# A change to a kernel

A Trainium2 kernel in raw Bass for eight cores. Each change is traced through the code before it is run; then its result is given, and at the end why.

## The inputs

From the reference program:

~~~python
kernel_name = 'mk_sandwich_d1_jaxref_4096_9d2f96'
def setup_inputs(seed: int = 0):
    np.random.seed(seed)
    _w = jnp.asarray
    def _L0_attn_setup():
        import jax, jax.numpy as jnp
        import numpy as np
        B, S, HID = (1, 2048, 4096)
        H, HK, D = (32, 8, 128)
        L = D // 4
        key = jax.random.key(seed)
        ks = jax.random.split(key, 7)
        s = 0.02
        return {'hidden_states': jax.random.normal(ks[0], (B, S, HID), jnp.float32), 'Wq': jax.random.normal(ks[1], (H * D, HID), jnp.float32) * s, 'Wk_down': jax.random.normal(ks[2], (HK * L, HID), jnp.float32) * s, 'Wv_down': jax.random.normal(ks[3], (HK * L, HID), jnp.float32) * s, 'Wk_up': jax.random.normal(ks[4], (HK * D, HK * L), jnp.float32) * s, 'Wv_up': jax.random.normal(ks[5], (HK * D, HK * L), jnp.float32) * s, 'Wo': jax.random.normal(ks[6], (HID, H * D), jnp.float32) * s}
    _L0_attn_in = _L0_attn_setup()
    def _L0_ffn_setup():
        import jax, jax.numpy as jnp
        import numpy as np
        N_EXPERTS = 28
        TOP_K = 2
        RANK = 8
        LORA_ALPHA = 16
        SCALING = LORA_ALPHA / RANK
        TEMP = 1.0
        key = jax.random.key(seed)
        ks = jax.random.split(key, 5)
        B, S, D_IN, D_OUT = (4, 2048, 4096, 4096)
        x = jax.random.normal(ks[0], (B, S, D_IN), dtype=jnp.float32)
        base_W = jax.random.normal(ks[1], (D_OUT, D_IN), dtype=jnp.float32) * (1.0 / np.sqrt(D_IN))
        gate_W = jax.random.normal(ks[2], (N_EXPERTS, D_IN), dtype=jnp.float32) * (1.0 / np.sqrt(D_IN))
        lora_A = jax.random.normal(ks[3], (N_EXPERTS, RANK, D_IN), dtype=jnp.float32) * (1.0 / np.sqrt(D_IN))
        lora_B = jax.random.normal(ks[4], (N_EXPERTS, D_OUT, RANK), dtype=jnp.float32) * 0.01
        return {'x': x, 'base_W': base_W, 'gate_W': gate_W, 'lora_A': lora_A, 'lora_B': lora_B}
    _L0_ffn_in = _L0_ffn_setup()
    _d = {
        "L0_attn_hidden_states": _L0_attn_in["hidden_states"],
        "L0_attn_Wq": _L0_attn_in["Wq"],
        "L0_attn_Wk_down": _L0_attn_in["Wk_down"],
        "L0_attn_Wv_down": _L0_attn_in["Wv_down"],
        "L0_attn_Wk_up": _L0_attn_in["Wk_up"],
        "L0_attn_Wv_up": _L0_attn_in["Wv_up"],
        "L0_attn_Wo": _L0_attn_in["Wo"],
        "L0_ffn_base_W": _L0_ffn_in["base_W"],
        "L0_ffn_gate_W": _L0_ffn_in["gate_W"],
        "L0_ffn_lora_A": _L0_ffn_in["lora_A"],
        "L0_ffn_lora_B": _L0_ffn_in["lora_B"],
    }
    _x0 = _d["L0_attn_hidden_states"]
    _d["L0_attn_hidden_states"] = jax.random.normal(jax.random.fold_in(jax.random.key(seed), 1), (2, 4096, 4096), dtype=_x0.dtype)
    del _x0
    return _d
~~~

## The kernel

This version passes the check below. Parts that the changes do not touch are left out, as marked.

~~~python
import math
import numpy as np
import concourse.bass as bass
import concourse.mybir as mybir
from concourse.bass_utils import run_bass_kernel_spmd
F32 = mybir.dt.float32
BF16 = mybir.dt.bfloat16
I32 = mybir.dt.int32
AF = mybir.ActivationFunctionType
AL = mybir.AluOpType
AX = mybir.AxisListType.X
SEQ = 4096
DM = 4096
EPS = 1e-5
SCALE = 1.0 / math.sqrt(128.0)
GSCALE = 2.0
NE = 28
KB = 1024
O_A = 16512
O_B = O_A + 64 * KB
O_C = O_B + 64 * KB
O_D = O_C + 32 * KB
# ... lines 23 to 27 left out
O_WS = O_BST + 384
O_R = O_WS + 1536
class T:
    pass
def tensors(nc):
# ... lines 33 to 54 left out
    A = lambda name, shape, dt, off: nc.alloc_sbuf_tensor_at(name, shape, dt, offset=off)
    t.XT = A("XT", [128, 32 * 1024], BF16, O_A)
    t.XR = [A("XR%d" % i, [128, 4096], BF16, O_A + i * 8 * KB) for i in range(7)]
    t.KF = [A("KF%d" % i, [128, 4096], BF16, O_A + i * 8 * KB) for i in range(2)]
    t.VF = [A("VF%d" % i, [128, 8192], BF16, O_A + (16 + 16 * i) * KB) for i in range(2)]
    t.WUP = A("WUP", [128, 4096], BF16, O_A + 56 * KB)
    t.Y = [A("Y%d" % i, [128, 4096], BF16, O_A + i * 8 * KB) for i in range(8)]
    t.Q = A("Q", [128, 2 * 32 * 512], BF16, O_B)
    t.F = t.Y[0:4] + [A("F%d" % i, [128, 4096], BF16, O_B + (i - 4) * 8 * KB) for i in range(4, 8)]
    t.WQ = [A("WQ0", [128, 4096], BF16, O_C), A("WQ1", [128, 4096], BF16, O_C + 8 * KB),
            A("WQ2", [128, 4096], BF16, O_D + 24 * KB)]
    t.XS = [A("XS%d" % i, [128, 4096], BF16, O_C + (16 + 8 * i) * KB) for i in range(2)]
    t.SQ = [A("SQ%d" % i, [128, 1024], BF16, O_C + (16 + 2 * i) * KB) for i in range(4)]
# ... lines 68 to 74 stand in the diff
    t.OSTB = [A("OSTB%d" % i, [128, 2048], F32, O_A + i * 8 * KB) for i in range(4)] + \
             [A("OSTB%d" % i, [128, 2048], F32, O_D + (i - 4) * 8 * KB) for i in range(4, 8)]
    t.ONES = A("ONES", [128, 128], BF16, O_ONES)
    t.IDENT = A("IDENT", [128, 128], BF16, O_ID)
# ... lines 79 to 88 left out
    t.ROWN = A("ROWN", [128, 1024], F32, O_R)
    t.MROWN = A("MROWN", [128, 1024], F32, O_R + 4 * KB)
    t.RBLK = [A("RBLK%d" % i, [128, 2 * 512], F32, O_R + i * 4 * KB) for i in range(2)]
    t.TMP = [A("TMP%d" % i, [128, 512], F32, O_R + (8 + 2 * i) * KB) for i in range(2)]
    t.IOTI = A("IOTI", [128, 160], I32, O_R + 8 * KB)
# ... lines 94 to 100 stand in the diff
    t.EX = A("EX", [128, 112], F32, O_R + 8 * KB + 448)
    t.MX = A("MX", [128, 32], F32, O_R + 8 * KB + 896)
    t.ZG = A("ZG", [128, 8], F32, O_R + 9 * KB)
    t.HS = [A("HS%d" % i, [128, 224], BF16, O_R + 9 * KB + 64 + 448 * i) for i in range(4)]
# ... lines 105 to 111 stand in the diff
    t.wqq_ld = [S("wqq_ld%d" % i) for i in range(8)]
    t.wq_ld = [S("wq_ld%d" % i) for i in range(3)]
# ... lines 114 to 127 left out
    t.xo_mm = S("xo_mm")
    t.xr_ld = [S("xr_ld%d" % i) for i in range(7)]
# ... lines 130 to 139 stand in the diff
    t.woc_st = [S("woc_st%d" % i) for i in range(8)]
    t.bwc_st = [S("bwc_st%d" % i) for i in range(8)]
# ... lines 142 to 146 left out
    t.xa_ld = S("xa_ld")
    t.lv_rdy, t.ls_rdy, t.lr_rdy = S("lv_rdy"), S("ls_rdy"), S("lr_rdy")
    t.r_rdy = S("r_rdy")
    t.yn_rdy, t.x1_rdy = S("yn_rdy"), S("x1_rdy")
    t.x1_st = [S("x1_st%d" % i) for i in range(4)]
    t.ut_ld = [S("ut_ld0"), S("ut_ld1")]
    t.bm_ld = [S("bm_ld0"), S("bm_ld1")]
    t.h_mm, t.gx_rdy, t.ge_rdy = S("h_mm"), S("gx_rdy"), S("ge_rdy")
    t.hs_rdy, t.hst_mm, t.hst_ev = S("hs_rdy"), S("hst_mm"), S("hst_ev")
    t.f_mm, t.f_ev = S("f_mm"), S("f_ev")
    t.fn_rdy, t.out_rdy = S("fn_rdy"), S("out_rdy")
    t.x1_ld = [S("x1_ld0"), S("x1_ld1")]
    t.outa_st = [S("outa_st0"), S("outa_st1")]
# ... lines 160 to 199 stand in the diff
def z_plan(half):
    load, out, first = [0] * 4, [], [True] * 4
    units = UNITS[:NU0] if half == 0 else UNITS[NU0:]
    for unit in units:
# ... lines 204 to 218 left out
            if not seen[m[1]]:
                m[3] = seen[m[1]] = True
# ... lines 221 to 227 stand in the diff
        if g < 7:
            items += [("K", g + 1, i) for i in range(4)]
            p = g // 2 + 1
# ... lines 231 to 264 stand in the diff
        stage, oc = p // 16, p % 8
        for q in range(4):
            out.append(("WO" if stage == 0 else "BW", oc * 4 + q))
            if stage == 0 and q == 3:
                freed.append(("y_mm", 4 * (p + 1)))
            else:
                used += 1
                freed.append(("w_mm", used))
            if p in LORA and q == 0:
                out += [("AG", 0), ("AG", 1)]
                used += 1
                freed += [("w_mm", used), ("h_mm", LORA[p] + 1)]
    return out, freed
STREAM, FREED = weight_stream()
TRANS = {}
FIRST = {}
for _n, _e in enumerate(STREAM):
# ... lines 282 to 288 stand in the diff
    g = nc.gpsimd
    g.iota(t.IOTI[:, 0:32], pattern=[[4, 32]], base=0, channel_multiplier=-1)
# ... lines 291 to 315 left out
    for n in range(24):
        if n < 7:
            g.wait_ge(t.xo_mm, n + 1)
# ... lines 319 to 325 left out
        if n == 6:
            g.wait_ge(t.kv_mm, 8)
            g.dma_start(out=t.WUP[:], in_=t.WKUV[:]).then_inc(t.wup_ld, 16)
# ... lines 329 to 335 left out
        g.dma_start(out=t.BMC[oc], in_=t.BM[oc]).then_inc(t.bmc_st, 16)
# ... lines 337 to 343 stand in the diff
        g.dma_start(out=t.XRA[:], in_=t.XOC[tile]).then_inc(t.xa_ld, 16)
    def reload(tile):
        if tile < 2:
            g.wait_ge(t.x1_rdy, 8)
# ... lines 348 to 357 left out
    for tile in range(4):
        residual(tile + 1)
        g.wait_ge(t.x1_rdy, tile + 1)
        g.dma_start(out=t.X1D[tile], in_=t.Y[tile][:]).then_inc(t.x1_st[tile], 16)
# ... lines 362 to 371 left out
def tensor_program(nc, t):
    pe = nc.tensor
    def chunk_sums(k, b):
        w = t.WQ[k % 3] if k < 32 else t.WKV[k - 32]
        for m in range(8):
            grp = m % 4
            mm = pe.matmul(bank(t, b)[grp * 32:(grp + 1) * 32, :], t.ONES[:, 0:32],
                           w[:, m * 512:(m + 1) * 512], start=(m < 4), stop=(m >= 4))
        mm.then_inc(t.cw_mm, 1)
# ... lines 381 to 386 left out
    def squares(c):
        pe.wait_ge(t.sq_rdy, c + 1)
        for e in range(2):
            mm = pe.matmul(bank(t, 6 + e), t.ONES[:], t.SQ[c % 4][:, e * 512:(e + 1) * 512],
                           start=(c == 0), stop=(c == 31))
        mm.then_inc(t.sq_mm, 1)
    pe.wait_ge(t.const_rdy, 1)
    for c in range(32):
# ... lines 395 to 399 left out
        for hd in range(2):
            for e in range(2):
                mm = pe.matmul(bank(t, 2 * hd + e), t.WQ[hd][:, c * 128:(c + 1) * 128],
                               t.XT[:, c * 1024 + e * 512:c * 1024 + (e + 1) * 512],
                               start=(c == 0), stop=(c == 31))
            if c == 31:
                mm.then_inc(t.qm_mm, 1)
        for e in range(2):
            mm = pe.matmul(bank(t, 4 + e), t.ONES[:],
                           t.XT[:, c * 1024 + e * 512:c * 1024 + (e + 1) * 512],
                           start=(c == 0), stop=(c == 31))
        if c == 31:
            mm.then_inc(t.own_mm, 1)
# ... lines 413 to 415 left out
    for hd in range(2, 32):
        b0 = (4, 0, 2)[(hd - 2) % 3]
# ... lines 418 to 422 left out
        for c in range(32):
            for e in range(2):
                mm = pe.matmul(bank(t, b0 + e), t.WQ[hd % 3][:, c * 128:(c + 1) * 128],
                               t.XT[:, c * 1024 + e * 512:c * 1024 + (e + 1) * 512],
                               start=(c == 0), stop=(c == 31))
            if c == 31:
                mm.then_inc(t.qm_mm, 1)
# ... lines 430 to 450 left out
    def own_down(c, e, cg):
        mm = pe.matmul(bank(t, e * 4 + cg), t.WKV[cg][:, c * 128:(c + 1) * 128],
                       t.XT[:, c * 1024 + e * 512:c * 1024 + (e + 1) * 512],
                       start=(c == 0), stop=(c == 31))
        if c == 31:
            mm.then_inc(t.kv_mm, 1)
        return mm
    pe.wait_ge(t.q_ev, 31)
    for c in range(8):
        for e in range(2):
            for cg in range(2):
                own_down(c, e, cg)
    pe.wait_ge(t.q_ev, 33)
    for c in range(8):
        for e in range(2):
            for cg in range(2, 4):
# ... lines 467 to 478 stand in the diff
            if c % 8 == 0:
                pe.wait_ge(t.xr_ld[n % 7], 16 * (n // 7 + 1))
            for cg in range(4):
                if c == 0:
                    pe.wait_ge(t.kv_ev, i * 4 + cg + 1)
                mm = pe.matmul(bank(t, (i % 2) * 4 + cg), t.WKV[cg][:, c * 128:(c + 1) * 128],
                               t.XR[n % 7][:, (c % 8) * 512:(c % 8 + 1) * 512],
                               start=(c == 0), stop=(c == 31))
                if c == 31:
# ... lines 488 to 530 stand in the diff
                    mm = pe.matmul(ps[:, tl * 256:(tl + 1) * 256], t.KCV[:, kc:kc + 128],
                                   t.WUP[:, 2048 + pair * 1024 + a * 256:2048 + pair * 1024 + (a + 1) * 256],
                                   start=(pair == 0), stop=(pair == 1))
# ... lines 534 to 546 stand in the diff
        kind, h, u = ENT[i]
        if kind != "S":
            return
        n, gk, half = h * NU + u, h // 4, 0 if u < NU0 else 1
        if MASKED[u]:
# ... lines 552 to 589 stand in the diff
        pe.wait_ge(t.ut_ld[half], 64)
        for k in range(2):
            wload(n + k)
            for tt in range(4):
                for c in range(16):
                    q = (half * 32 + k * 16 + c) * 512
                    mm = pe.matmul(bank(t, b0 + tt)[:, 0:252], t.Q[:, q + tt * 128:q + (tt + 1) * 128],
                                   t.W[(n + k) % 4][:, c * 252:(c + 1) * 252],
                                   start=(k == 0 and c == 0), stop=(k == 1 and c == 15))
            if k == 0:
                mm.then_inc(t.w_mm, 1)
        mm.then_inc(t.h_mm, 1)
    def gated_rows(half, b0):
        pe.wait_ge(t.hs_rdy, half * 4 + 4)
        for tt in range(4):
            pe.transpose(bank16(t, b0)[:, 512 + tt * 128:512 + (tt + 1) * 128],
                         t.HS[tt][:, 0:128], t.IDENT[:])
            tp = pe.transpose(bank16(t, b0 + 1)[0:96, 512 + tt * 128:512 + (tt + 1) * 128],
                              t.HS[tt][:, 128:224], t.IDENT[:])
        tp.then_inc(t.hst_mm, 1)
    def evicted(p, tt):
        if p == 0:
            pe.wait_ge(t.exp_rdy, 32 * NU)
            return
        if p == 1:
            pe.wait_ge(t.on_rdy, 64)
            return
        if p < 18:
            pe.wait_ge(t.y_ev, (p - 2) * 4 + tt + 1)
        else:
            pe.wait_ge(t.f_ev, (p - 18) * 4 + tt + 1)
        if p - 1 in LORA:
            pe.wait_ge(t.hst_ev, LORA[p - 1] + 1)
    def others_evicted(p):
        if p <= 16:
            pe.wait_ge(t.y_ev, 4 * p)
        else:
            pe.wait_ge(t.f_ev, 4 * (p - 16))
    def product(p, c, tt):
        half = p // 8 % 2
# ... lines 630 to 634 left out
        half, b = p // 8 % 2, (p - 16) % 2
# ... lines 636 to 641 left out
    for p in range(31):
        other = (1 - p % 2) * 4
        for c in range(32):
            if c % 8 == 0:
# ... lines 646 to 651 stand in the diff
                mm = product(p, c, tt)
                if c == 31 and p < 16:
                    mm.then_inc(t.y_mm, 1)
            if c % 8 == 7 and (c < 31 or p >= 16):
                mm.then_inc(t.w_mm, 1)
            if p in LORA and c == 7:
                others_evicted(p)
                lora_rows(LORA[p], FIRST[p, 0] + 1, other)
            if p in LORA and c == 26:
                gated_rows(LORA[p], other)
# ... lines 662 to 664 left out
    for tt in range(4):
# ... lines 666 to 671 left out
def vector_program(nc, t):
# ... lines 673 to 681 left out
    def weight_sums(k, b):
# ... lines 683 to 686 left out
        hi = t.WSH[:, (n % 2) * 256:(n % 2) * 256 + 128]
        lo = t.WSH[:, (n % 2) * 256 + 128:(n % 2) * 256 + 256]
# ... lines 689 to 693 left out
        v.tensor_tensor(lo, t.WSUM[:], hi, AL.subtract).then_inc(t.ws_rdy, 1)
# ... lines 695 to 720 left out
    def q_evict(hd):
        b0 = hd * 2 if hd < 2 else (4, 0, 2)[(hd - 2) % 3]
# ... lines 723 to 778 left out
    for k in range(32):
        cg = k % 4
# ... lines 781 to 796 left out
        for s2 in range(2):
            rows = slice(s2 * 64, s2 * 64 + 64)
            op = v.scalar_tensor_tensor(kcv[pb:pb + 64, 2 * cg + s2, uv // 2, :], mr[rows, :],
                                        t.NCS[rows, 32 + cg:33 + cg], tmp[rows, :], AL.mult, AL.add)
        op.then_inc(t.kv_ev, 1)
    def mask(h, u):
# ... lines 803 to 810 stand in the diff
            if len(grp) == 1:
                op = v.tensor_tensor(buf[:, grp[0]:grp[0] + 32], buf[:, grp[0]:grp[0] + 32], t.TRI[:], AL.mult)
            else:
                step = grp[1] - grp[0]
                two = bass.AP(buf[:].tensor, buf[:].offset + grp[0],
                              [list(buf[:].ap[0]), [step, 2], [1, 32]])
# ... lines 817 to 857 stand in the diff
            tile = half * 4 + tt
            v.wait_ge(t.y_ev, p * 4 + tt + 1)
            v.bn_stats(t.BSTY[:, tile * 48 + oc * 6:tile * 48 + oc * 6 + 6],
                       t.Y[tile][:, oc * 512:(oc + 1) * 512])
    def f_statistics(p, tt):
        half, oc = p // 8 % 2, p % 8
# ... lines 864 to 886 left out
    def y_norm_factors(no, half):
        sm, var = aggregate(no, range(half * 4, half * 4 + 4))
        v.tensor_single_scalar(sm[:, 8:12], var, EPS, AL.add).then_inc(t.lv_rdy, 1)
# ... lines 890 to 892 left out
        v.tensor_tensor(bias, bias, t.MX8[:, half * 4:half * 4 + 4], AL.subtract).then_inc(t.lr_rdy, 1)
    def add_residual(tile):
        v.wait_ge(t.yn_rdy, tile + 1)
        v.wait_ge(t.xa_ld, 16 * (tile + 1))
        for hf in range(2):
            cols = slice(hf * 2048, (hf + 1) * 2048)
            op = v.tensor_tensor(t.Y[tile][:, cols], t.Y[tile][:, cols], t.XRA[:, cols], AL.add)
        op.then_inc(t.x1_rdy, 1)
    def x1_statistics(no, tile):
# ... lines 902 to 906 left out
        if tile % 4 == 3:
# ... lines 908 to 910 left out
            v.tensor_single_scalar(sm[:, 8:12], var, EPS, AL.add)
            v.drain().then_inc(t.lv_rdy, 1)
            v.tensor_single_scalar(t.VE8[:, tile - 3:tile + 1], sm[:, 8:12], EPS, AL.mult)
    def x1_scale(no, half):
        v.wait_ge(t.ls_rdy, no + 1)
        v.reciprocal(t.R8[:, half * 4:half * 4 + 4], group(no)[:, 12:16])
    def gate(half, b0):
        lg = t.LG[:].rearrange("p (t e) -> p t e", t=4, e=NE)
        ex = t.EX[:].rearrange("p (t e) -> p t e", t=4, e=NE)
        mx = t.MX[:].rearrange("p (t e) -> p t e", t=4, e=8)
        v.wait_ge(t.h_mm, half + 1)
        v.drain()
        for tt in range(4):
# ... lines 924 to 926 left out
        for tt in range(4):
            v.max(mx[:, tt, :], lg[:, tt, :])
        v.drain()
        v.tensor_tensor(ex, lg, mx[:, :, 0:1].broadcast_to([128, 4, NE]), AL.subtract).then_inc(t.gx_rdy, 1)
# ... lines 931 to 945 left out
        for tt in range(4):
            gt = ex[:, tt, :].rearrange("p (e o) -> p e o", e=NE, o=1).broadcast_to([128, NE, 8])
            v.tensor_tensor(t.HS[tt][:].rearrange("p (e r) -> p e r", e=NE, r=8),
                            bank(t, b0 + tt)[:, 0:224].rearrange("p (e r) -> p e r", e=NE, r=8),
                            gt, AL.mult).then_inc(t.hs_rdy, 1)
        v.wait_ge(t.hst_mm, half + 1)
        v.tensor_copy(t.HST[:, half * 512:(half + 1) * 512], bank16(t, b0)[:, 512:1024])
        v.tensor_copy(t.HST[0:96, 1024 + half * 512:1024 + (half + 1) * 512],
                      bank16(t, b0 + 1)[0:96, 512:1024]).then_inc(t.hst_ev, 1)
    def inside(p):
        other = (1 - p % 2) * 4
        if p in LORA:
            x1_scale(1 + 2 * LORA[p], LORA[p])
            gate(LORA[p], other)
    def f_norm_factors(no, tiles):
        sm, var = aggregate(no, tiles)
        n = len(tiles)
        v.tensor_tensor(sm[:, 8:8 + n], var, t.VE8[:, tiles[0]:tiles[0] + n], AL.add).then_inc(t.lv_rdy, 1)
    def f_norm_shift(no, tiles):
        bias = shift(no, len(tiles))
        v.tensor_tensor(bias, bias, t.MX8[:, tiles[0]:tiles[0] + len(tiles)], AL.add).then_inc(t.lr_rdy, 1)
    def final(tile, hf):
        cols = slice(hf * 2048, (hf + 1) * 2048)
# ... lines 969 to 981 left out
        v.tensor_tensor(out[:], x[:, cols], t.F[tile][:, cols], AL.add).then_inc(t.out_rdy, 1)
# ... lines 983 to 997 left out
        for tt in range(4):
# ... lines 999 to 1006 left out
        for tt in range(4):
            f_statistics(p, tt)
    for tt in range(4):
        one = [4 + tt]
# ... lines 1011 to 1017 left out
def scalar_program(nc, t):
# ... lines 1019 to 1025 left out
    s.activation(t.ROWN[:], t.ROWN[:], AF.Sqrt).then_inc(t.own_sd, 1)
    for i in range(6):
# ... lines 1028 to 1056 stand in the diff
        for tt in range(4):
            s.wait_ge(t.y_mm, p * 4 + tt + 1)
            s.activation(t.Y[half * 4 + tt][:, oc * 512:(oc + 1) * 512], bank(t, p % 2 * 4 + tt),
                         AF.Identity).then_inc(t.y_ev, 1)
    def f_evict(p, tt):
        half, oc = p // 8 % 2, p % 8
# ... lines 1063 to 1070 left out
    def sd(no, n):
        sm = group(no)
        s.wait_ge(t.lv_rdy, no + 1)
        s.activation(sm[:, 12:12 + n], sm[:, 8:8 + n], AF.Sqrt).then_inc(t.ls_rdy, 1)
    def y_norm(no, tile):
        sm, k = group(no), tile % 4
        s.wait_ge(t.lr_rdy, 1 + tile // 4)
        s.activation(t.Y[tile][:], t.Y[tile][:], AF.Identity, bias=sm[:, 20 + k:21 + k],
                     scale=sm[:, 16 + k:17 + k]).then_inc(t.yn_rdy, 1)
    def f_norm(no, tile):
        sm, k = group(no), tile % 4 if tile < 4 else 0
        s.wait_ge(t.lr_rdy, 3 if tile < 4 else tile)
        for hf in range(2):
            cols = slice(hf * 2048, (hf + 1) * 2048)
            s.activation(t.F[tile][:, cols], t.F[tile][:, cols], AF.Identity, bias=sm[:, 20 + k:21 + k],
                         scale=sm[:, 16 + k:17 + k]).then_inc(t.fn_rdy, 1)
    def inside(p):
        if p in LORA:
            sd(1 + 2 * LORA[p], 4)
            s.wait_ge(t.gx_rdy, LORA[p] + 1)
            s.activation(t.EX[:], t.EX[:], AF.Exp).then_inc(t.ge_rdy, 1)
    for p in range(8):
        y_evict(p)
    sd(0, 4)
# ... lines 1095 to 1104 left out
        for tt in range(4):
# ... lines 1106 to 1110 left out
        for tt in range(4):
            f_evict(p, tt)
    for tt in range(4):
# ... lines 1114 to 1116 left out
def sync_program(nc, t):
    sp = nc.sync
    sp.dma_start(out=t.THR[:], in_=t.THRD[:]).then_inc(t.thr_ld, 16)
    sp.wait_ge(t.mean_rd, 2)
    sp.dma_start(out=t.MXD.rearrange("(o c) -> o c", o=1, c=1024), in_=t.MROWN[0:1, :]).then_inc(t.mx_st, 16)
    for i in range(6):
        sp.wait_ge(t.rm_rdy, i + 1)
        sp.dma_start(out=t.RMD[i].rearrange("k (p t) -> p k t", p=128, t=4),
                     in_=t.SM[:, i * 20 + 12:i * 20 + 20].rearrange("p (k t) -> p k t", k=2, t=4)
                     ).then_inc(t.rm_st[i], 16)
    for i in range(6):
        sp.wait_ge(t.rm_st[i], 16)
        sp.wait_ge(t.kv_ev, 8 if i < 2 else 8 + (i - 1) * 4)
        sp.dma_start(out=t.RBLK[i % 2][:].rearrange("p (k q) -> p k q", k=2, q=512),
                     in_=t.RMD[i].partition_broadcast(128)).then_inc(t.rb_ld[i % 2], 16)
    sp.wait_ge(t.mx_st, 16)
    for e in range(2):
        sp.dma_start(out=t.MX8[e:128:2, :], in_=t.MXD[e * 512:(e + 1) * 512].rearrange("(t p) -> p t", t=8, p=64),
                     allow_slow_non_contiguous=True).then_inc(t.mx_ld, 16)
    def freed(n):
        kind, count = FREED[n]
        if kind == "y_mm":
            sp.wait_ge(t.y_mm, count)
        elif kind == "h_mm":
            sp.wait_ge(t.h_mm, count)
        else:
            sp.wait_ge(t.w_mm, count)
    def lora_b(k):
        if k == 0:
            sp.wait_ge(t.bmc_st, 128)
            sp.wait_ge(t.on_rdy, 64)
        if k >= 2:
            sp.wait_ge(t.f_mm, 4 * (k - 1))
        sp.dma_start(out=t.BMS[k % 2][:], in_=t.BMC[k % 8]).then_inc(t.bm_ld[k % 2], 16)
    ut = t.Q[:].rearrange("p (h c q) -> p h c q", h=2, c=32, q=512)
    sp.wait_ge(t.k_mm, 32)
    sp.wait_ge(t.v_mm, 32)
    for n, (kind, i) in enumerate(STREAM):
        if n >= 4:
            freed(n - 4)
        if kind == "WO":
            sp.wait_ge(t.woc_st[i // 4], 64)
            sp.dma_start(out=t.W[n % 4][:], in_=t.WOC[i]).then_inc(t.w_ld[n % 4], 16)
        elif kind == "AG":
            sp.wait_ge(t.agc_st, 32)
            sp.dma_start(out=t.W[n % 4][:, 0:4032], in_=t.AGC[i]).then_inc(t.w_ld[n % 4], 16)
        else:
            sp.wait_ge(t.bwc_st[i // 4], 64)
            sp.dma_start(out=t.W[n % 4][:], in_=t.BWC[i]).then_inc(t.w_ld[n % 4], 16)
        if n in TRANS:
            half, tt = divmod(TRANS[n], 4)
            sp.wait_ge(t.x1_rdy, TRANS[n] + 1)
            sp.dma_start_transpose(ut[:, half, :, tt * 128:(tt + 1) * 128], t.Y[TRANS[n]][:]
                                   ).then_inc(t.ut_ld[half], 16)
        if n == FIRST[14, 1]:
            lora_b(0)
            lora_b(1)
        for k in range(2, 16):
            if n == FIRST[16 + k, 1]:
                lora_b(k)
    for k in range(8):
        sp.wait_ge(t.out_rdy, 9 + k)
        sp.dma_start(out=t.OUT[(4 + k // 2) * 128:(5 + k // 2) * 128, (k % 2) * 2048:(k % 2 + 1) * 2048],
                     in_=t.OSTB[k][:]).then_inc(t.outb_st, 16)
    sp.wait_ge(t.outb_st, 128)
# ... lines 1182 to 1240 left out
~~~

## The check

Each version is built for the chip and then run in the instruction-level simulator with its race detector on. The run must end, and the outputs must be finite and agree with the reference within bounds. A version can fail by a data race, a semaphore race, a deadlock, NaN or inf, wrong values, a read of memory that it has not written, or a refusal by the build. The simulator fills memory that was never written with NaN and refuses most reads of bytes that still belong to an earlier tile.

## Change 1, to the kernel above

~~~diff
--- before.py
+++ after.py
@@ -68,7 +68,7 @@
     t.KCV = A("KCV", [128, 8 * 4 * 512], BF16, O_C)
     t.W = [A("W%d" % i, [128, 4096], BF16, O_C + i * 8 * KB) for i in range(4)]
     t.WKV = [A("WKV%d" % i, [128, 4096], BF16, O_D + i * 8 * KB) for i in range(4)]
-    t.P = [A("P%d" % i, [128, 1024], BF16, O_D + i * 2 * KB) for i in range(16)]
+    t.P = [A("P%d" % i, [128, 1536], BF16, O_D + i * 3 * KB) for i in range(10)]
     t.XRA = A("XRA", [128, 4096], BF16, O_D)
     t.X1R = [A("X1R%d" % i, [128, 4096], BF16, O_D + i * 8 * KB) for i in range(2)]
     t.OSTA = [A("OSTA%d" % i, [128, 2048], F32, O_D + (16 + 8 * i) * KB) for i in range(2)]
@@ -94,7 +94,7 @@
     t.IOTF = A("IOTF", [128, 160], F32, O_R + 10 * KB)
     t.ZS = [A("ZS%d" % i, [128, 512], BF16, O_R + i * KB) for i in range(2)]
     t.RZ = A("RZ", [128, 512], F32, O_R + 2 * KB)
-    t.OSB = A("OSB", [128, 512], F32, O_R + 4 * KB)
+    t.OSB = [A("OSB%d" % i, [128, 512], F32, O_R + (4 + 2 * i) * KB) for i in range(2)]
     t.BMS = [A("BMS%d" % i, [128, 1024], BF16, O_R + 2 * i * KB) for i in range(2)]
     t.HST = A("HST", [128, 2 * 1024], BF16, O_R + 4 * KB)
     t.LG = A("LG", [128, 112], F32, O_R + 8 * KB)
@@ -105,7 +105,8 @@
     t.MX8 = A("MX8", [128, 8], F32, O_R + 12 * KB)
     t.R8 = A("R8", [128, 8], F32, O_R + 12 * KB + 32)
     t.VE8 = A("VE8", [128, 8], F32, O_R + 12 * KB + 64)
-    t.PS = [nc.alloc_psum_tensor("ps%d" % i, [128, 1024], F32) for i in range(4)]
+    t.PS = [nc.alloc_psum_tensor("ps%d" % i, [128, 1536], F32) for i in range(2)]
+    t.PO = nc.alloc_psum_tensor("po", [128, 1024], F32)
     S = nc.alloc_semaphore
     t.iota_rdy, t.thr_ld, t.const_rdy = S("iota_rdy"), S("thr_ld"), S("const_rdy")
     t.xt_ld = [S("xt_ld%d" % i) for i in range(16)]
@@ -130,10 +131,12 @@
     t.xr_mm = S("xr_mm")
     t.kv_mm, t.kv_ev = S("kv_mm"), S("kv_ev")
     t.wup_ld = S("wup_ld")
-    t.k_mm, t.ka_ev = S("k_mm"), S("ka_ev")
-    t.v_mm, t.va_ev = S("v_mm"), S("va_ev")
+    t.k_mm, t.v_mm = S("k_mm"), S("v_mm")
+    t.ka_ev, t.va_ev = S("ka_ev"), S("va_ev")
+    t.kd_ev, t.vd_ev = S("kd_ev"), S("vd_ev")
     t.s_mm, t.exp_rdy, t.msk_rdy = S("s_mm"), S("exp_rdy"), S("msk_rdy")
     t.z_mm = S("z_mm")
+    t.o_mm = S("o_mm")
     t.z_cp, t.o_cp = S("z_cp"), S("o_cp")
     t.n_mm, t.n_rd = S("n_mm"), S("n_rd")
     t.on_rdy = S("on_rdy")
@@ -160,40 +163,44 @@
     t.outb_st = S("outb_st")
     return t
 def bank(t, b):
-    return t.PS[b // 2][:, (b % 2) * 512:(b % 2 + 1) * 512]
+    if b < 6:
+        return t.PS[b // 3][:, (b % 3) * 512:(b % 3 + 1) * 512]
+    return t.PO[:, (b - 6) * 512:(b - 5) * 512]
 def bank16(t, b):
     return bank(t, b).bitcast(BF16)
 class Piece:
     def __init__(self, kt, q0, off, strip):
         self.kt, self.q0, self.n, self.off, self.strip = kt, q0, 512 - q0, off, strip
 def half_units(half):
-    units = []
+    banks, k0 = [], 16 * half
     if half == 1:
-        for i in range(8):
-            units.append([Piece(2 * i, 0, 0, False), Piece(2 * i + 1, 0, 512, False)])
-    k0 = 16 * half
-    banks = [[0]] + [[i, 16 - i] for i in range(1, 8)]
-    for b in range(0, 8, 2):
-        unit = []
-        for j in range(2):
-            off = j * 512
-            for k in banks[b + j]:
-                unit.append(Piece(k0 + k, 32 * k, off, True))
-                off += 512 - 32 * k
-        units.append(unit)
-    units.append([Piece(k0 + 8, 256, 0, True)])
-    return units
+        banks += [[Piece(i, 0, 0, False)] for i in range(16)]
+    for ks in [[0]] + [[i, 16 - i] for i in range(1, 8)] + [[8]]:
+        one, off = [], 0
+        for k in ks:
+            one.append(Piece(k0 + k, 32 * k, off, True))
+            off += 512 - 32 * k
+        banks.append(one)
+    units = [banks[b:b + 3] for b in range(0, len(banks), 3)]
+    for unit in units:
+        for j, one in enumerate(unit):
+            for p in one:
+                p.off += j * 512
+    return [[p for one in unit for p in one] for unit in units]
 UNITS = half_units(0) + half_units(1)
 NU = len(UNITS)
-NU0 = 5
-ZB_END = (4, 8, 12, 17)
-NPR = 16
-LAG = 5
+NU0 = 3
+WIDTH = [max(p.off + p.n for p in u) for u in UNITS]
+ZB = {5: (0, 2), 8: (3, 7), 11: (8, 11)}
+NZ = len(ZB)
+NSLOT = 2
+NPR = 10
+LAG = 3
 MASKED = [any(p.strip for p in u) for u in UNITS]
 NMASK = sum(MASKED)
 def zbatch(n):
     h, u = divmod(n, NU)
-    return h * 4 + sum(u > e for e in ZB_END)
+    return h * NZ + sum(u > hi for lo, hi in ZB.values())
 def masks_to(n):
     h, u = divmod(n, NU)
     return h * NMASK + sum(MASKED[:u + 1])
@@ -221,7 +228,7 @@
     return out
 ZPLAN = z_plan(0) + z_plan(1)
 def entries():
-    out = [("K", 0, i) for i in range(4)]
+    out = []
     pre = [("V", 0, i) for i in range(8)]
     for g in range(8):
         items = []
@@ -231,34 +238,48 @@
             if p < 4:
                 items += [("V", p, (g % 2) * 4 + i) for i in range(4)]
         for uu in range(4 * NU):
-            if g == 0 and uu < 8:
-                out.append(pre[uu])
-            out.append(("S", g * 4 + uu // NU, uu % NU))
-            if uu % 8 == 5 and uu // 8 < len(items):
-                out.append(items[uu // 8])
+            h, u = g * 4 + uu // NU, uu % NU
+            out.append(("S", h, u))
+            if h == 0 and u < 6:
+                out += [pre.pop(0) for _ in range(3 if u == 0 else 1)]
+            if u in (2, 4) and items and h > 0:
+                out.append(items.pop(0))
+        if g == 0:
+            out += items
     return out
 ENT = entries()
+INDEX = {e: i for i, e in enumerate(ENT)}
 S_NO = {}
 for _e in ENT:
     if _e[0] == "S":
         S_NO[_e] = len(S_NO)
-HALF_END = {i: (e[1], 0 if e[2] == NU0 - 1 else 1) for i, e in enumerate(ENT)
-            if e[0] == "S" and e[2] in (NU0 - 1, NU - 1)}
-def inverse_steps():
-    out, free = {}, 0
-    for e in sorted(HALF_END):
-        j = max(e + LAG + 3, free)
-        for part in range(5):
-            while j + 1 < len(ENT) and ENT[j + 1][0] != "S":
-                j += 1
-            out[j] = (*HALF_END[e], part)
-            j += 1
-        free = j
+LATE = 2
+def spreads():
+    out = {}
+    for h in range(32):
+        out[INDEX["S", h, 5] + 1] = 2 * h
+        out[INDEX["S", h, 11] + 1] = 2 * h + 1
     return out
-INVERSE = inverse_steps()
+SPREAD = spreads()
+def half_steps():
+    out = {}
+    def put(j, *what):
+        out.setdefault(j, []).append(what)
+    for h in range(32):
+        put(INDEX["S", h, 2] + LATE, "o", h, 0)
+        put(INDEX["S", h, 5] + LATE, "z", h, 0)
+        put(INDEX["S", h, 11] + LATE, "o", h, 1)
+        put(INDEX["S", h, 11] + LATE, "z", h, 1)
+        for half, u in ((0, 5), (1, 11)):
+            e = INDEX["S", h, u] + 1 + LATE
+            put(e, "r", h, half, 0)
+            put(e + 1, "r", h, half, 1)
+            put(e + 1, "s", h, half)
+    return out
+STEPS = half_steps()
 def pass_of(stage, half, oc):
     return stage * 16 + half * 8 + oc
-LORA = {pass_of(0, 1, 5): 0, pass_of(1, 0, 5): 1}
+LORA = {pass_of(0, 1, 6): 0, pass_of(1, 0, 6): 1}
 def weight_stream():
     out, freed, used = [], [], 0
     for p in range(32):
@@ -282,7 +303,7 @@
     if _e[0] != "AG":
         FIRST[(len(FIRST) // 4, len(FIRST) % 4)] = _n
 for _k in range(8):
-    TRANS[FIRST[pass_of(_k // 4, 1 - _k // 4, 1 + _k % 4), 3]] = _k
+    TRANS[FIRST[pass_of(_k // 4, 1 - _k // 4, 2 + _k % 4), 3]] = _k
 SUMS = list(range(28)) + [32, 28, 33, 29, 34, 30, 35, 31]
 SUM_NO = {k: n for n, k in enumerate(SUMS)}
 def gpsimd_program(nc, t):
@@ -337,7 +358,7 @@
     for n in range(32):
         g.dma_start(out=t.BWC[n], in_=t.BW[n]).then_inc(t.bwc_st[n // 4], 16)
     g.wait_ge(t.xoc_st, 128)
-    g.wait_ge(t.z_mm, 128)
+    g.wait_ge(t.z_mm, 32 * NZ)
     def residual(tile):
         if tile > 0:
             g.wait_ge(t.x1_rdy, tile)
@@ -467,12 +488,26 @@
                 mm = own_down(c, e, cg)
         if c % 4 == 3:
             mm.then_inc(t.xo_mm, 1)
-    for c in range(8, 32):
+    for c in range(8, 24):
         for e in range(2):
             for cg in range(4):
                 mm = own_down(c, e, cg)
-        if c % 4 == 3 and c < 31:
+        if c % 4 == 3:
             mm.then_inc(t.xo_mm, 1)
+    for e in range(2):
+        for c in range(24, 32):
+            for cg in range(4):
+                mm = own_down(c, e, cg)
+            if e == 1 and c == 27:
+                mm.then_inc(t.xo_mm, 1)
+    def k_item(a, b, ps):
+        for j2 in range(2):
+            for pair in range(2):
+                kc = ((2 * b + j2) * 4 + pair) * 512
+                mm = pe.matmul(ps[:, j2 * 512:(j2 + 1) * 512],
+                               t.WUP[:, pair * 1024 + a * 128:pair * 1024 + (a + 1) * 128],
+                               t.KCV[:, kc:kc + 512], start=(pair == 0), stop=(pair == 1))
+        mm.then_inc(t.k_mm, 1)
     for i in range(6):
         for c in range(32):
             n = i * 4 + c // 8
@@ -488,43 +523,58 @@
                     mm.then_inc(t.kv_mm, 1)
             if c % 8 == 7 and c < 31:
                 mm.then_inc(t.xr_mm, 1)
+            if i == 5 and c in (15, 19, 23, 27):
+                b = (c - 15) // 4
+                if b == 0:
+                    pe.wait_ge(t.wup_ld, 16)
+                    pe.wait_ge(t.kv_ev, 28)
+                if b >= 1:
+                    pe.wait_ge(t.ka_ev, b)
+                k_item(0, b, t.PS[0])
+    def k_ready(a, n):
+        if a == 0:
+            pe.wait_ge(t.ka_ev, n)
+        else:
+            pe.wait_ge(t.kd_ev, (a - 1) * 4 + n)
+    def v_ready(p, n):
+        if p == 0:
+            pe.wait_ge(t.va_ev, min(n, 4))
+            if n > 4:
+                pe.wait_ge(t.vd_ev, n - 4)
+        else:
+            pe.wait_ge(t.vd_ev, 4 + (p - 1) * 8 + n)
     def slot_free(j):
-        if j < 2:
-            pe.wait_ge(t.kv_ev, 28)
+        if j == 0:
+            pe.wait_ge(t.ka_ev, 4)
             return
-        kind, a, b = ENT[j - 2]
+        if j == 1:
+            pe.wait_ge(t.kv_ev, 30)
+            return
+        kind, a, b = ENT[j - NSLOT]
         if kind == "S":
-            pe.wait_ge(t.exp_rdy, S_NO[ENT[j - 2]] + 1)
+            pe.wait_ge(t.exp_rdy, S_NO[ENT[j - NSLOT]] + 1)
         elif kind == "K":
-            pe.wait_ge(t.ka_ev, a * 4 + b + 1)
-        else:
-            pe.wait_ge(t.va_ev, a * 8 + b + 1)
+            k_ready(a, b + 1)
+        else:
+            v_ready(a, b + 1)
     def front(j):
         kind, a, b = ENT[j]
-        ps = t.PS[j % 2]
+        ps = t.PS[j % NSLOT]
         slot_free(j)
         if kind == "S":
             gk = a // 4
             half = 0 if b < NU0 else 1
-            pe.wait_ge(t.ka_ev, gk * 4 + max(p.kt for p in UNITS[b]) // 8 + 1)
+            k_ready(gk, max(p.kt for p in UNITS[b]) // 8 + 1)
             for p in UNITS[b]:
                 q = (half * 32 + a) * 512
                 mm = pe.matmul(ps[:, p.off:p.off + p.n], t.KF[gk % 2][:, p.kt * 128:(p.kt + 1) * 128],
                                t.Q[:, q + p.q0:q + 512], start=True, stop=True)
             mm.then_inc(t.s_mm, 1)
         elif kind == "K":
+            k_item(a, b, ps)
+        else:
             if a == 0:
-                pe.wait_ge(t.wup_ld, 16)
-            for j2 in range(2):
-                for pair in range(2):
-                    kc = ((2 * b + j2) * 4 + pair) * 512
-                    mm = pe.matmul(ps[:, j2 * 512:(j2 + 1) * 512],
-                                   t.WUP[:, pair * 1024 + a * 128:pair * 1024 + (a + 1) * 128],
-                                   t.KCV[:, kc:kc + 512], start=(pair == 0), stop=(pair == 1))
-            mm.then_inc(t.k_mm, 1)
-        else:
-            if a == 0:
-                pe.wait_ge(t.kv_ev, 32)
+                pe.wait_ge(t.kv_ev, 28 + b // 2 + 1)
             for tl in range(4):
                 for pair in range(2):
                     kc = (b * 4 + 2 + pair) * 512 + tl * 128
@@ -534,13 +584,16 @@
             mm.then_inc(t.v_mm, 1)
     def zsum(h, lo, hi):
         half = 0 if hi < NU0 else 1
-        if lo in (0, NU0) and 2 * h + half > 0:
-            pe.wait_ge(t.z_cp, 2 * h + half)
+        if lo in (0, NU0):
+            if 2 * h + half > 0:
+                pe.wait_ge(t.n_rd, 2 * h + half)
+            else:
+                pe.wait_ge(t.kv_ev, 32)
         for u in range(lo, hi + 1):
             buf = t.P[(h * NU + u) % NPR]
             for p, grp, first, last in ZPLAN[u]:
                 st = t.QRT if (half == 0 and p.kt == 0) else t.ONES
-                mm = pe.matmul(bank(t, 6)[grp * 32:(grp + 1) * 32, p.q0:512], st[:, 0:32],
+                mm = pe.matmul(bank(t, 7)[grp * 32:(grp + 1) * 32, p.q0:512], st[:, 0:32],
                                buf[:, p.off:p.off + p.n], start=first, stop=last)
         mm.then_inc(t.z_mm, 1)
     def back(i):
@@ -552,38 +605,33 @@
             pe.wait_ge(t.msk_rdy, masks_to(n))
         else:
             pe.wait_ge(t.exp_rdy, n + 1)
-        pe.wait_ge(t.va_ev, (gk // 2) * 8 + max(p.kt for p in UNITS[u]) // 4 + 1)
-        if u == 0:
-            if h > 0:
-                pe.wait_ge(t.on_rdy, 2 * h - 1)
-        elif u == NU0:
-            if h > 0:
-                pe.wait_ge(t.o_cp, h)
+        v_ready(gk // 2, max(p.kt for p in UNITS[u]) // 4 + 1)
+        if u in (0, NU0):
+            if 2 * h + half > 0:
+                pe.wait_ge(t.o_cp, 2 * h + half)
+            else:
+                pe.wait_ge(t.kv_ev, 31)
         for k, p in enumerate(UNITS[u]):
             v0 = p.kt * 256 + (gk % 2) * 128
-            pe.matmul(bank(t, 4 + half)[:, p.q0:512], t.VF[(gk // 2) % 2][:, v0:v0 + 128],
-                      t.P[n % NPR][:, p.off:p.off + p.n],
-                      start=(u in (0, NU0) and k == 0),
-                      stop=(u in (NU0 - 1, NU - 1) and k == len(UNITS[u]) - 1))
-        if u in ZB_END:
-            b = ZB_END.index(u)
-            zsum(h, ZB_END[b - 1] + 1 if b else 0, u)
+            mm = pe.matmul(bank(t, 6)[:, p.q0:512], t.VF[(gk // 2) % 2][:, v0:v0 + 128],
+                           t.P[n % NPR][:, p.off:p.off + p.n],
+                           start=(u in (0, NU0) and k == 0),
+                           stop=(u in (NU0 - 1, NU - 1) and k == len(UNITS[u]) - 1))
+        if u in (NU0 - 1, NU - 1):
+            mm.then_inc(t.o_mm, 1)
+        if u in ZB:
+            zsum(h, *ZB[u])
     def spread(m):
         pe.wait_ge(t.z_cp, m + 1)
-        if m > 0:
-            pe.wait_ge(t.n_rd, m)
         pe.matmul(bank(t, 7), t.B32[:], t.ZS[m % 2][:], start=True, stop=True).then_inc(t.n_mm, 1)
     for j in range(LAG):
         front(j)
-    halves = 0
-    for i in range(len(ENT) + 4):
+    for i in range(len(ENT)):
         if i + LAG < len(ENT):
             front(i + LAG)
-        if i - 3 in HALF_END:
-            spread(halves)
-            halves += 1
-        if i < len(ENT):
-            back(i)
+        if i in SPREAD:
+            spread(SPREAD[i])
+        back(i)
     def wload(n):
         pe.wait_ge(t.w_ld[n % 4], 16 * (n // 4 + 1))
     def lora_rows(half, n, b0):
@@ -646,6 +694,8 @@
                 wload(FIRST[p, c // 8])
             if p == 0 and (c == 0 or c >= 28):
                 pe.wait_ge(t.on_rdy, 2 * max(c, 27) + 1)
+            if p == 0 and c == 4:
+                spread(63)
             for tt in range(4):
                 if c == 0:
                     evicted(p, tt)
@@ -803,8 +853,8 @@
         n = h * NU + u
         v.wait_ge(t.exp_rdy, n + 1)
         buf = t.P[n % NPR]
-        offs = [p.off for p in UNITS[u]]
-        groups = [[o for o in offs if o < 512], [o for o in offs if o >= 512]]
+        offs = [p.off for p in UNITS[u] if p.strip]
+        groups = [[o for o in offs if o // 512 == b] for b in range(3)]
         for grp in groups:
             if not grp:
                 continue
@@ -817,41 +867,50 @@
                 tri = t.TRI[:].rearrange("p (o k) -> p o k", o=1, k=32).broadcast_to([128, 2, 32])
                 op = v.tensor_tensor(two, two, tri, AL.mult)
         op.then_inc(t.msk_rdy, 1)
-    def half_out(h, half):
-        v.wait_ge(t.z_mm, zbatch(h * NU + (NU0 - 1 if half == 0 else NU - 1)) + 1)
+    def item_evict(j, kind, a, b):
+        ps = t.PS[j % NSLOT][:, 0:1024]
+        if kind == "K":
+            v.wait_ge(t.k_mm, a * 4 + b + 1)
+            if a >= 2:
+                v.wait_ge(t.s_mm, (a - 1) * 4 * NU)
+            v.tensor_copy(t.KF[a % 2][:, b * 1024:(b + 1) * 1024], ps).then_inc(t.kd_ev, 1)
+        elif a > 0 or b >= 4:
+            v.wait_ge(t.v_mm, a * 8 + b + 1)
+            if a >= 2:
+                v.wait_ge(t.z_mm, (a - 1) * 8 * NZ)
+            v.tensor_copy(t.VF[a % 2][:, b * 1024:(b + 1) * 1024], ps).then_inc(t.vd_ev, 1)
+    def half_step(what, h, half, part=0):
         m = 2 * h + half
-        if m >= 2:
-            v.wait_ge(t.n_mm, m - 1)
-        v.drain()
-        v.tensor_copy(t.ZS[m % 2][:], bank(t, 6)).then_inc(t.z_cp, 1)
-        if half == 1:
-            v.tensor_copy(t.OSB[:], bank(t, 5)).then_inc(t.o_cp, 1)
-    def inverse(m, part):
-        v.wait_ge(t.n_mm, m + 1)
-        v.drain()
-        cols = slice(part * 128, (part + 1) * 128)
-        op = v.reciprocal(t.RZ[:, cols], bank(t, 7)[:, cols])
-        if part == 3:
-            op.then_inc(t.n_rd, 1)
-    def scale_out(h, half):
-        q = (half * 32 + h) * 512
-        v.drain()
-        src = bank(t, 4) if half == 0 else t.OSB[:]
-        v.tensor_tensor(t.Q[:, q:q + 512], src, t.RZ[:], AL.mult).then_inc(t.on_rdy, 1)
-    for j in range(max(INVERSE) + 1):
+        if what == "o":
+            v.wait_ge(t.o_mm, m + 1)
+            v.drain()
+            v.tensor_copy(t.OSB[half][:], bank(t, 6)).then_inc(t.o_cp, 1)
+        elif what == "z":
+            v.wait_ge(t.z_mm, zbatch(h * NU + (NU0 - 1 if half == 0 else NU - 1)) + 1)
+            if m >= 2:
+                v.wait_ge(t.n_mm, m - 1)
+            v.tensor_copy(t.ZS[half][:], bank(t, 7)).then_inc(t.z_cp, 1)
+        elif what == "r":
+            v.wait_ge(t.n_mm, m + 1)
+            if part == 0:
+                v.drain()
+            cols = slice(part * 256, (part + 1) * 256)
+            op = v.reciprocal(t.RZ[:, cols], bank(t, 7)[:, cols])
+            if part == 1:
+                op.then_inc(t.n_rd, 1)
+        else:
+            q = (half * 32 + h) * 512
+            v.drain()
+            v.tensor_tensor(t.Q[:, q:q + 512], t.OSB[half][:], t.RZ[:], AL.mult).then_inc(t.on_rdy, 1)
+    for j in range(max(STEPS) + 1):
         if j < len(ENT):
             kind, a, b = ENT[j]
-            if kind == "S":
-                if MASKED[b]:
-                    mask(a, b)
-        if j in INVERSE:
-            h, half, part = INVERSE[j]
-            if part < 4:
-                inverse(2 * h + half, part)
-            else:
-                scale_out(h, half)
-        if j - LAG + 1 in HALF_END:
-            half_out(*HALF_END[j - LAG + 1])
+            if kind != "S":
+                item_evict(j, kind, a, b)
+            elif MASKED[b]:
+                mask(a, b)
+        for step in STEPS.get(j, []):
+            half_step(*step)
     def y_statistics(p):
         half, oc = p // 8, p % 8
         for tt in range(4):
@@ -1028,29 +1087,22 @@
         s.wait_ge(t.var4_rdy, i + 1)
         sd = t.SM[:, i * 20 + 8:i * 20 + 12]
         s.activation(sd, sd, AF.Sqrt).then_inc(t.sd4_rdy, 1)
-    def up_evict(j, a, b):
-        if ENT[j][0] == "K":
-            s.wait_ge(t.k_mm, a * 4 + b + 1)
-            if a >= 2:
-                s.wait_ge(t.s_mm, (a - 1) * 4 * NU)
-            s.activation(t.KF[a % 2][:, b * 1024:b * 1024 + 1024], t.PS[j % 2][:, 0:1024], AF.Copy
-                         ).then_inc(t.ka_ev, 1)
-        else:
-            s.wait_ge(t.v_mm, a * 8 + b + 1)
-            if a >= 2:
-                s.wait_ge(t.z_mm, (a - 1) * 32)
-            s.activation(t.VF[a % 2][:, b * 1024:b * 1024 + 1024], t.PS[j % 2][:, 0:1024], AF.Copy
+    for b in range(4):
+        s.wait_ge(t.k_mm, b + 1)
+        s.activation(t.KF[0][:, b * 1024:(b + 1) * 1024], t.PS[0][:, 0:1024], AF.Copy).then_inc(t.ka_ev, 1)
+    for j, (kind, a, b) in enumerate(ENT):
+        if kind == "V" and a == 0 and b < 4:
+            s.wait_ge(t.v_mm, b + 1)
+            s.activation(t.VF[0][:, b * 1024:(b + 1) * 1024], t.PS[j % NSLOT][:, 0:1024], AF.Copy
                          ).then_inc(t.va_ev, 1)
-    for j, ent in enumerate(ENT):
-        if ent[0] != "S":
-            up_evict(j, *ent[1:])
+        if kind != "S":
             continue
-        n = S_NO[ent]
-        wid = 1024 if len(UNITS[ent[2]]) > 1 else UNITS[ent[2]][0].n
+        n = a * NU + b
+        wid = WIDTH[b]
         s.wait_ge(t.s_mm, n + 1)
         if n >= NPR:
             s.wait_ge(t.z_mm, zbatch(n - NPR) + 1)
-        s.activation(t.P[n % NPR][:, 0:wid], t.PS[j % 2][:, 0:wid], AF.Exp, scale=SCALE
+        s.activation(t.P[n % NPR][:, 0:wid], t.PS[j % NSLOT][:, 0:wid], AF.Exp, scale=SCALE
                      ).then_inc(t.exp_rdy, 1)
     def y_evict(p):
         half, oc = p // 8, p % 8
~~~

### Trace

1. The diff in order.
- `t.P`: ten [128,1536] bf16 buffers of 3 KB at O_D. `t.OSB`: two 2 KB buffers at O_R+4 KB and +6 KB.
- PSUM: `t.PS` is two three-bank tensors and `t.PO` one two-bank tensor; `bank()` follows.
- Semaphores `kd_ev`, `vd_ev`, `o_mm` are added.
- `half_units`: units of three banks; NU0=3, ZB, WIDTH, NSLOT=2, NPR=10, LAG=3.
- `entries`: the K items of group 0 leave, and the V items of `pre` are placed 3,1,1,1,1,1 after head 0's first units.
- `spreads` and `half_steps` replace `inverse_steps`; LORA and TRANS move by one pass.
- GpSimd waits `z_mm` 32*NZ.
- TensorE: own_down is reordered, K items run inside i==5, and slot_free, front, zsum, back and the spread calls are new. `spread(63)` moves to p==0, c==4.
- VectorE: three-bank masks, `item_evict`, `half_step`. ScalarE: K0 and the first four V evictions, then the exps.

2. Space. 3+3+2 banks are 8 banks. P ends at O_D+30 KB inside the 32 KB region. OSB ends at O_R+8 KB, where LG starts. All fit.

3. Units by hand. Half 0 has banks [0],[1,15],[2,14],[3,13],[4,12],[5,11],[6,10],[7,9],[8], so three units. Half 1 has 16+9=25 banks, so nine units; NU=12. Unit 2 is 1024+256=1280 wide, unit 11 is 256, the others 1536. Every column that exp reads was written by the unit's matmuls. ZB covers 0-2, 3-7, 8-11, and `zbatch` gives 0, 1, 2 on those ranges. This is consistent.

4. own_down. `xo_mm`: two increments from c<8, four at c=11,15,19,23, and one at e==1, c==27, seven in all as the loads need. At the last, chunks 24-27 are read for both e. `kv_mm` keeps its order, e=0 cg 0-3 and then e=1. Closed.

5. Does a K item inside i==5 overwrite a live XR? KF[0] is XR[0]'s bytes. At i=5, n=20..23 uses XR 6,0,1,2, so XR[0] is last read at c=15, and K item 0 comes after c=15's matmuls. The Trainium skill's tensor engine page states that matmuls complete in program order, so `k_mm` 1 covers that read. PS[0] banks 0-1 held i=4's cg 0-1, and `pe.wait_ge(t.kv_ev, 28)` covers their eviction. Closed.

6. First use of the slots. Entry 0 waits `ka_ev` 4. Entry 1 uses banks 3-5 and waits `kv_ev` 30, which covers i=5's cg 0 and 1 on banks 4 and 5. Bank 6 waits 31 and bank 7 waits 32. V item b waits 28+b//2+1; the printed index `2 * cg + s2` puts block b in cg=b//2. Closed.

7. The entry list at the start. `out = []`. At u=0 comes S(0,0) and then `pre.pop(0)` three times; at u=1 comes S(0,1) and one pop.
- 0: S(0,0)
- 1, 2, 3: V(0,0), V(0,1), V(0,2)
- 4: S(0,1)
- 5: V(0,3)
- 6: S(0,2)
- 7: V(0,4)

8. What does back(0) need? `v_ready(gk // 2, max(p.kt for p in UNITS[u]) // 4 + 1)` with gk=0. UNITS[0] is the first three banks, with kt 0, 1, 15, 2, 14; the maximum is 15, so n=15//4+1=4. `v_ready(0, 4)` runs `pe.wait_ge(t.va_ev, min(n, 4))`, that is `va_ev` >= 4. One V item makes four key tiles (tl 0..3), so tile 15 does belong to item 3, and the count is not slack.

9. When is V(0,3) issued? `for j in range(LAG): front(j)` issues entries 0, 1, 2. Iteration i=0 issues `front(i + LAG)` = front(3), which is V(0,2); SPREAD has no entry 0; then comes `back(i)` = back(0). V(0,3) is entry 5, issued by front(5) at iteration i=2, after back(0) on the same TensorE stream.

10. Can `va_ev` reach 4 in another way? Its increment stands only in ScalarE's `if kind == "V" and a == 0 and b < 4`, after `s.wait_ge(t.v_mm, b + 1)`. `v_mm` comes only from front on a V entry. With entries 0-3 issued, `v_mm` is 3 and `va_ev` is at most 3. ScalarE's stream is exp of entry 0, V0, V1, V2, then exp of entry 4, which waits on `s_mm` 2. VectorE masks unit 0, finds nothing to evict for b<4 at entries 1-3, and waits at entry 4 for `exp_rdy` 2. Neither engine adds to `va_ev`.

11. Are the waits before that one reachable? front(2) needs entry 0's exp, whose `s_mm` comes from front(0). front(3) needs entry 1's eviction, `va_ev` 1. back(0) first waits `msk_rdy` 1, which VectorE gives. Each is met, so TensorE does arrive at `va_ev` >= 4 and stops there.

12. Was the distance sufficient before? The old list was K0-K3, V0, S(0,0), V1, S(0,1), V2, S(0,2), V3, with S(0,0) at 5 and V3 at 10. With LAG=5, front(10) was issued before back(5), so it just sufficed. The new list has S(0,0) at 0 and V3 at 5 with LAG=3: two entries short.

13. The later places. Step "o" at index(S,h,2)+2 waits on back at index(S,h,2), whose front(+3) needs only entry +1. Step "z" has the same distance. Zsum of half 1 waits `n_rd` 2h+1, which VectorE gives at index(S,h,5)+4 without needing that zsum. Exp of unit 10 waits for zsum(0,2), issued at unit 5's back. None of these forms a cycle. The half-1 spread of head 31 would be index len(ENT), outside the loop, and `spread(63)` supplies it.

14. Forecast. The space, bank and buffer-reuse checks close. On every schedule TensorE stops in its first back call at `va_ev` >= 4, while the matmuls that would raise the count to 4 stand later on its own stream. ScalarE, VectorE and the later streams then wait for ever. A deadlock is expected, before any output exists.

Verdict before the run: it deadlocks (chance of passing: 3 in 100).

### Result

The version deadlocked.

~~~text
DeadlockException: Deadlock detected!
simulate(): machine quiescent with 5 timeline(s) still parked — deadlock:
  Core 0: PE waits for ACT, ACT waits for PE.
  Core 0: PE is stuck at I-4360 (EventSemaphore, just before kernel.py:616): va_ev (Sem175) is 3 and must be >= 4. ACT I-19688 (Activation, kernel.py:1096) would add 1, but comes 3 instructions after I-19685, where ACT is stuck.
  Core 0: ACT is stuck at I-19685 (EventSemaphore, just before kernel.py:1105): s_mm (Sem178) is 1 and must be >= 2. PE I-4374 (Matmult, kernel.py:570) would add 1, but comes 14 instructions after I-4360, where PE is stuck; 382 more instructions would add to it.
  Core 0: SP is stuck at I-21185 (EventSemaphore, just before kernel.py:1211): k_mm (Sem172) is 4 and must be >= 32. PE I-4637 (Matmult, kernel.py:507) would add 1, but comes 277 instructions after I-4360, where PE is stuck; 27 more instructions would add to it.
  Core 0: PL is stuck at I-445 (EventSemaphore, just before kernel.py:365): z_mm (Sem181) is 0 and must be >= 96. PE I-4511 (Matmult, kernel.py:596) would add 1, but comes 151 instructions after I-4360, where PE is stuck; 95 more instructions would add to it.
  Core 0: DVE is stuck at I-17206 (EventSemaphore, just before kernel.py:868): exp_rdy (Sem179) is 1 and must be >= 2. ACT I-19686 (Activation, kernel.py:1105) would add 1, but comes 1 instruction after I-19685, where ACT is stuck; 382 more instructions would add to it.
~~~

## Trying a fix

Steps 8 to 10 found this fault: PE's first `back` waits at kernel.py:616 for `va_ev` 4 and sees 3, since V(0,3) stands five entries after S(0,0) with LAG=3. ACT's stop at `s_mm` 1 of 2 and the SP, PL and DVE stops follow from it.

~~~diff
--- before.py
+++ after.py
@@ -229,6 +229,6 @@
 ZPLAN = z_plan(0) + z_plan(1)
 def entries():
-    out = []
-    pre = [("V", 0, i) for i in range(8)]
+    out = [("V", 0, 0)]
+    pre = [("V", 0, i) for i in range(1, 8)]
     for g in range(8):
         items = []
@@ -241,5 +241,5 @@
             h, u = g * 4 + uu // NU, uu % NU
             out.append(("S", h, u))
-            if h == 0 and u < 6:
+            if h == 0 and u < 5:
                 out += [pre.pop(0) for _ in range(3 if u == 0 else 1)]
             if u in (2, 4) and items and h > 0:
~~~

The list becomes V0, S(0,0), V1, V2, V3, S(0,1). `front(4)` issues V3 before `back(1)`, so `va_ev` reaches 4. The pops are 3+1+1+1+1=7, eight V items with the first. V0 uses banks 0-1 after `ka_ev` 4 and S(0,0) banks 3-5 after `kv_ev` 30. From S(0,5) to V7 only the early indices move, and S(0,6) stays at 14. The remaining risk is a fault behind the deadlock, in the never-run later schedule. Chance of passing: 82 in 100.

The patched version passed the check.

The pass confirms that issuing V(0,3) ahead of `back(1)` cures the deadlock, and that no second fault stops the simulated run; it was not run on a chip. The patch gives up S(0,0) as the first entry. The forecast's "From S(0,5) to V7 only the early indices move" is imprecise: entries 0-1 and each pair from 4-5 to 12-13 swap places.

## Why change 1 failed

The rule comes from the code: a wait cannot be met by work queued behind it on the same engine. Before the change, the look-ahead of five entries was exactly the distance from the first score unit to its last V item, so the producer was issued just ahead of its consumer. A chip would hang too (not run).

The trace in hindsight. The forecast was right. Steps 7 to 11 decided it: the entry list, the count needed, the last front before back(0), and the other engines' stopping points. The message shows the count 4, the value 3 and those stopping points. Step 1's summary of ScalarE is loose, since the exps are interleaved with the V evictions and the first exp precedes them, as step 10 has it. Step 6's "Entry 1 uses banks 3-5" names the whole slot: entry 1 is V(0,0), which writes only banks 3 and 4, and the wait for `kv_ev` 30 covers them. Step 12's comparison recounts correctly. The failing run stops before the places in step 13; the patched version keeps those waits and passes the simulator. No second fault showed.

To carry over. When a change alters the look-ahead or the order of a software-pipelined list on an in-order engine, recount for each consumer, the first included, whether every producer on that engine that its wait needs is issued ahead of it.
